# A change to a kernel

A Trainium2 kernel in Tile for eight cores. Each change is traced through the code before it is run; then its result is given, and at the end why.

## The inputs

From the reference program:

~~~python
kernel_name = 'mk_audio_tower_d2_tok_audfeat4096_r4_3700bc'
~~~

The reference program's inputs, by name, type and shape, before any split over the cores:

~~~text
x: bfloat16 [16, 64, 2048]
L0_tok_conv_in_w: bfloat16 [128, 64, 7]
L0_tok_dw_w: bfloat16 [128, 1, 5]
L0_tok_dw_b: bfloat16 [128]
L0_tok_pw_w: bfloat16 [128, 128, 1]
L0_tok_gn1_w: bfloat16 [128]
L0_tok_gn1_b: bfloat16 [128]
L0_tok_gn2_w: bfloat16 [128]
L0_tok_gn2_b: bfloat16 [128]
L0_attn_Wq: bfloat16 [4096, 1024]
L0_attn_Wk: bfloat16 [1024, 1024]
L0_attn_Wv: bfloat16 [1024, 1024]
L0_attn_Wo: bfloat16 [1024, 4096]
L0_ffn_route_w: bfloat16 [8, 1024]
L0_ffn_A: bfloat16 [8, 16, 1024]
L0_ffn_Bw: bfloat16 [8, 1024, 16]
L1_ffn_W: bfloat16 [1024, 1024]
L1_ffn_b: bfloat16 [1024]
L1_ffn_Wq: bfloat16 [256, 1024]
L1_ffn_Wk: bfloat16 [256, 1024]
L1_ffn_A: bfloat16 [8, 16, 1024]
L1_ffn_Bm: bfloat16 [8, 1024, 16]
~~~

## The kernel

This version passes the check below.

~~~python
import contextlib
import itertools
import ml_dtypes
import numpy as np
import concourse.bass as bass
import concourse.tile as tile
from concourse import mybir
from concourse.libnrt import PhysicalAddress, get_dma_mask_from_physical, logical_to_physical_core_id
F32 = mybir.dt.float32
BF = mybir.dt.bfloat16
I32 = mybir.dt.int32
U32 = mybir.dt.uint32
ALU = mybir.AluOpType
ACT = mybir.ActivationFunctionType
AX = mybir.AxisListType
GROUPS = [list(range(8))]
ALL = ("core_a", "core_b", "hbm")
EPS = 1e-5
RSQRT_MAGIC = 520030195.48
RSQRT_C0 = (0.5 * 0.5 ** (1.0 / 3.0)) ** (1.0 / 3.0)
D = 1024
def input_shard_spec():
    return {
        "x": (ALL, None, None),
        "L0_attn_Wq": (ALL, None),
        "L0_attn_Wk": (ALL, None),
        "L0_attn_Wv": (ALL, None),
        "L0_attn_Wo": (None, ALL),
        "L0_ffn_A": (ALL, None, None),
        "L0_ffn_Bw": (None, ALL, None),
        "L1_ffn_W": (ALL, None),
        "L1_ffn_Wq": (ALL, None),
        "L1_ffn_Wk": (ALL, None),
        "L1_ffn_A": (ALL, None, None),
        "L1_ffn_Bm": (None, ALL, None),
    }
def _consts():
    bf = ml_dtypes.bfloat16
    t = np.arange(128, dtype=np.float64)
    inv = 1.0 / 500000.0 ** (np.arange(0, 128, 2, dtype=np.float64) / 128)
    ang = np.concatenate([inv, inv])[:, None] * t[None, :]
    cos, sin = np.cos(ang) * 128.0 ** -0.25, np.sin(ang) * 128.0 ** -0.25
    sgn = np.where(np.arange(128) < 64, 1.0, -1.0)[:, None]
    sq = np.concatenate([np.eye(128), cos, sin * sgn], axis=1)
    n = np.arange(512)
    even, odd = np.arange(0, 512, 2), np.arange(1, 512, 2)
    cols = []
    for f in (even, odd):
        th = 2 * np.pi * ((n[:, None] * f[None, :]) % D) / D
        fc, fs = np.cos(th), np.sin(th)
        if f[0] == 0:
            fc[:, 0] = (-1.0) ** n
        cols += [fc, fs]
    fwd = np.concatenate(cols, axis=1).reshape(4, 128, D).transpose(1, 0, 2).reshape(128, 4 * D)
    lag = np.arange(1, 513)
    f = np.concatenate([even, odd])
    inv_c = np.cos(2 * np.pi * ((f[:, None] * lag[None, :]) % D) / D) * (2.0 / D)
    inv_c[0] = (-1.0) ** lag / D
    inv_c = inv_c.reshape(4, 128, 512).transpose(1, 0, 2).reshape(128, 2048)
    return sq.astype(bf), fwd.astype(bf), inv_c.astype(bf)
def kernel(tc, ins, outs):
    nc = tc.nc
    out = outs[0]
    sq_np, fwd_np, inv_np = _consts()
    sq_d = nc.inline_tensor(sq_np, name="c_sq")
    fwd_d = nc.inline_tensor(fwd_np, name="c_fwd")
    inv_d = nc.inline_tensor(inv_np, name="c_inv")
    zd = [nc.dram_tensor(f"zd{b}", [128 * 2048, 1], BF) for b in range(2)]
    with (
        tc.sbuf_pool(name="const", bufs=1) as cp,
        tc.sbuf_pool(name="big", bufs=1) as big,
        tc.sbuf_pool(name="src", bufs=1) as sp,
        tc.sbuf_pool(name="keep", bufs=1) as kp,
        tc.sbuf_pool(name="small", bufs=4) as sm,
        tc.psum_pool(name="ps", bufs=6) as pm,
        tc.psum_pool(name="pt", bufs=2) as pt,
    ):
        def psum():
            return pm.tile([128, 512], F32, name="m", tag="m")
        def psum_t():
            return pt.tile([128, 1024], BF, name="t", tag="t")
        def rsqrt_steps(z, v, neg_var=False):
            ve = sm.tile([128, 1], F32, name="ve")
            t = sm.tile([128, 1], F32, name="tt")
            if neg_var:
                nc.vector.tensor_scalar(ve[:], v, 0.0, EPS, ALU.min, ALU.subtract)
            else:
                nc.vector.tensor_scalar(ve[:], v, -1.0, EPS, ALU.mult, ALU.subtract)
            yield
            nc.vector.tensor_scalar(z[:].bitcast(I32), ve[:].bitcast(I32), -0.5, RSQRT_MAGIC, ALU.mult, ALU.add)
            yield
            c = RSQRT_C0
            for _ in range(2):
                nc.vector.scalar_tensor_tensor(t[:], z[:], ve[:], z[:], ALU.mult, ALU.mult)
                yield
                nc.vector.scalar_tensor_tensor(z[:], t[:], 3.0 * c * c, z[:], ALU.add, ALU.mult)
                yield
                c = 2.0 * c ** 3
        def rsqrt(v, neg_var=False):
            z = sm.tile([128, 1], F32, name="z")
            run(rsqrt_steps(z, v, neg_var))
            return z
        def run(*gens):
            live = list(gens)
            while live:
                live = [g for g in live if next(g, live) is not live]
        def transpose8(xn, dst3, both=False):
            for half in range(2):
                p = psum_t()
                for k in range(4):
                    c = half * 512 + k * 128
                    nc.tensor.transpose(p[:, k * 128:(k + 1) * 128], xn[:, c:c + 128], ident)
                copy = nc.scalar.copy if half and not both else nc.vector.tensor_copy
                copy(dst3[:, half * 4:half * 4 + 4, :], p[:, 0:512].rearrange("p (k t) -> p k t", k=4))
        x2t = kp.tile([128, 2, 2056], BF, name="x2t", tag="x2")
        nc.vector.memset(x2t[:, :, 0:4], 0.0)
        nc.vector.memset(x2t[:, :, 2048:2056], 0.0)
        warm = cp.tile([1, 2], F32, name="warm")
        nc.vector.memset(warm[:], 0.0)
        wz = kp.tile([128, 512], BF, name="wz", tag="pe", bufs=3)
        nc.gpsimd.memset(wz[:], 0.0)
        csq = cp.tile([128, 384], BF, name="csq")
        nc.sync.dma_start(csq[:, 0:128], sq_d[:, 0:128])
        wc = kp.tile([128, 64, 7], BF, name="wc", tag="qb", bufs=2)
        nc.scalar.dma_start(wc[:], ins["L0_tok_conv_in_w"][:, :, :])
        nc.sync.dma_start(x2t[0:64, 0, 3:2051], ins["x"][0, :, :])
        nc.scalar.dma_start(x2t[64:128, 0, 2:2050], ins["x"][0, :, :])
        pw = kp.tile([128, 128], BF, name="pw")
        nc.scalar.dma_start(pw[:], ins["L0_tok_pw_w"][:, :, 0])
        kvraw = kp.tile([128, 2, 1024], BF, name="kvraw", tag="v")
        nc.sync.dma_start(kvraw[:, 0, :], ins["L0_attn_Wk"][:, :])
        nc.scalar.dma_start(kvraw[:, 1, :], ins["L0_attn_Wv"][:, :])
        nc.sync.dma_start(x2t[0:64, 1, 3:2051], ins["x"][1, :, :])
        nc.scalar.dma_start(x2t[64:128, 1, 2:2050], ins["x"][1, :, :])
        nc.sync.dma_start(csq[:, 128:384], sq_d[:, 128:384])
        ident = csq[:, 0:128]
        cosT = csq[:, 128:256]
        sinS = csq[:, 256:384]
        dww = cp.tile([128, 5], BF, name="dww")
        nc.gpsimd.dma_start(dww[:], ins["L0_tok_dw_w"][:, 0, :])
        prm = cp.tile([128, 5], BF, name="prm")
        for i, nm in enumerate(["dw_b", "gn1_w", "gn1_b", "gn2_w", "gn2_b"]):
            nc.gpsimd.dma_start(prm[:, i:i + 1], ins[f"L0_tok_{nm}"][:].rearrange("(p o) -> p o", o=1))
        oT0 = sp.tile([128, 8192 // 2], BF, name="oT0", tag="oT0")
        qraw = oT0[:].rearrange("p (a f) -> p a f", a=4)
        for i in range(2):
            nc.sync.dma_start(qraw[:, 2 * i:2 * i + 2, :], ins["L0_attn_Wq"][i * 256:(i + 1) * 256, :].rearrange("(a p) f -> p a f", p=128))
        bw_raw = kp.tile([128, 2, 8, 16], BF, name="bw_raw")
        for i, nm in enumerate(["L0_ffn_Bw", "L1_ffn_Bm"]):
            nc.scalar.dma_start(bw_raw[:, i, :, :], ins[nm].rearrange("e o r -> o e r"))
        wraw = kp.tile([128, 1024], BF, name="wraw", tag="xn", bufs=2)
        nc.sync.dma_start(wraw[:], ins["L1_ffn_W"][:, :])
        fraw = kp.tile([128, 1024], BF, name="fraw", tag="xn", bufs=2)
        nc.gpsimd.dma_start(fraw[0:32, :], ins["L1_ffn_Wq"][:, :])
        nc.gpsimd.dma_start(fraw[32:64, :], ins["L1_ffn_Wk"][:, :])
        nc.gpsimd.dma_start(fraw[64:80, :], ins["L1_ffn_A"][0, :, :])
        nc.gpsimd.dma_start(fraw[80:96, :], ins["L0_ffn_A"][0, :, :])
        rw_raw = kp.tile([64, 128], BF, name="rw_raw")
        nc.scalar.dma_start(rw_raw[:], ins["L0_ffn_route_w"].rearrange("e (k p) -> (e k) p", p=128))
        prf = cp.tile([128, 5], F32, name="prf")
        ones = cp.tile([128, 128], F32, name="ones")
        nc.vector.memset(ones[:], 1.0 / 128.0)
        iota8 = cp.tile([128, 8], F32, name="iota8")
        nc.gpsimd.iota(iota8[:], pattern=[[1, 8]], base=0, channel_multiplier=0, allow_small_or_imprecise_dtypes=True)
        rowoff = cp.tile([128, 2], F32, name="rowoff")
        nc.gpsimd.iota(rowoff[:], pattern=[[1022, 2]], base=1, channel_multiplier=2048, allow_small_or_imprecise_dtypes=True)
        nc.gpsimd.tensor_copy(prf[:], prm[:])
        mA = big.tile([128, 10, 8, 128], BF, name="mA", tag="O0")
        oraw = mA[:, 6:10].rearrange("p a k o -> p (a k o)").rearrange("p (c d) -> p c d", c=8)
        mKV = mA[:, 0:2]
        mQ = mA[:, 2:6]
        mO = sp.tile([128, 4, 1024], BF, name="mO", tag="mO")
        mL = sp.tile([128, 2048], BF, name="mL", tag="mL")
        def wtrans(dst, raw, evac=None):
            p = psum_t()
            for k in range(8):
                nc.tensor.transpose(p[:, k * 128:(k + 1) * 128], raw(k), ident)
            done = lambda evac: evac(dst, p[:].rearrange("p (k o) -> p k o", k=8))
            return done(evac) if evac else done
        def sends(items):
            with tc.collective(replica_groups=GROUPS, shared_outs=[d for d, _ in items], sems=len(items)) as cc:
                incs = [
                    cc.remote_dma_broadcast_einops(d, s, remote_sem=sem, repeat="R p f -> S p R f")
                    for (d, s), sem in zip(items, cc.sems)
                ]
                for (d, _), sem, inc in zip(items, cc.sems, incs):
                    cc.wait_inc(sem, inc, acquire=[d])
        eKV = big.tile([128, 8, 2048], BF, name="eKV", tag="KV")
        eQ = [big.tile([128, 8, 2048], BF, name=f"eQ{i}", tag=f"Q{i}") for i in range(2)]
        eO = [None, None]
        def group_affine(mv, gamma, beta, s, bb, bias=None, idle=0):
            if bias is not None:
                nc.vector.tensor_tensor(mv[:, 0:1], mv[:, 0:1], bias, ALU.add)
                yield
            nc.vector.scalar_tensor_tensor(mv[:, 1:2], mv[:, 0:1], mv[:, 0:1], mv[:, 1:2], ALU.mult, ALU.add)
            p = psum_t()[:].bitcast(F32)
            for _ in range(idle):
                nc.tensor.matmul(p[:, 256:512], wz[:, 0:128], wz[:, 0:256], start=True, stop=True)
            nc.tensor.matmul(p[:, 0:2], ones[:], mv[:], start=True, stop=True)
            yield
            tot = sm.tile([128, 2], F32, name="tot")
            nc.vector.tensor_copy(tot[:], p[:, 0:2])
            yield
            var = sm.tile([128, 1], F32, name="var")
            nc.vector.scalar_tensor_tensor(var[:], tot[:, 0:1], tot[:, 0:1], tot[:, 1:2], ALU.mult, ALU.subtract)
            shift = sm.tile([128, 1], F32, name="shift")
            if bias is not None:
                nc.vector.tensor_tensor(shift[:], bias, tot[:, 0:1], ALU.subtract)
            else:
                nc.vector.tensor_scalar(shift[:], tot[:, 0:1], -1.0, None, ALU.mult)
            yield
            r = sm.tile([128, 1], F32, name="z")
            steps = rsqrt_steps(r, var[:], neg_var=True)
            next(steps)
            nc.vector.tensor_tensor(shift[:], shift[:], gamma, ALU.mult)
            yield
            yield from steps
            nc.vector.tensor_tensor(s[:], r[:], gamma, ALU.mult)
            nc.vector.scalar_tensor_tensor(bb[:], shift[:], r[:], beta, ALU.mult, ALU.add)
        h = [None, None]
        m0 = cp.tile([128, 2], F32, name="m0")
        one = cp.tile([128, 128], BF, name="one")
        nc.gpsimd.memset(one[:], 1.0)
        def conv1_mm(b, c, p):
            for m in range(4):
                nc.tensor.matmul(p[:], wcT[:, m, :], x2t[:, b, c * 512 + 2 * m:c * 512 + 2 * m + 512], start=(m == 0), stop=(m == 3))
        def affine_tiles():
            return sm.tile([128, 1], F32, name="gs"), sm.tile([128, 1], F32, name="gb")
        def conv1_gn(mv, s, bb):
            return group_affine(mv, prf[:, 1:2], prf[:, 2:3], s, bb)
        def conv1_pad(b):
            g = kp.tile([128, 2, 1028], BF, name=f"g{b}", tag=f"g{b}")
            nc.vector.memset(g[:, :, 0:1], 0.0)
            nc.vector.memset(g[:, :, 1025:1028], 0.0)
            return g
        def conv1_act(g, pc, s, bb, cs):
            for c in cs:
                nc.scalar.activation(
                    g[:, :, 256 * c + 1:256 * c + 257], pc[c][:].rearrange("p (t r) -> p r t", r=2),
                    ACT.Gelu, bias=bb[:], scale=s[:])
        def conv2_mm(g, c, p):
            for k in range(5):
                o = c * 512 + k // 2
                nc.tensor.matmul(p[:], w2[:, k, :], g[:, k % 2, o:o + 512], start=(k == 0), stop=(k == 4))
        def warmup(n):
            p = psum_t()[:].bitcast(F32)
            for _ in range(n):
                nc.tensor.matmul(p[:], wz[:, 0:128], wz[:], start=True, stop=True)
        def bn(st, i, p):
            nc.vector.bn_stats(st[:, i, :], p[:])
        def bn_sum(st, n):
            mv = sm.tile([128, 2], F32, name="mv")
            nc.vector.bn_aggr(mv[:], st[:, 0:n, :].rearrange("p a b -> p (a b)"))
            return mv
        def conv2_gn(mv, s, bb, idle=0):
            return group_affine(mv, prf[:, 3:4], prf[:, 4:5], s, bb, cbias[:], idle)
        def conv2_act(b, pc, s, bb):
            h[b] = kp.tile([128, 1024], F32, name=f"h{b}", tag=f"h{b}")
            for c in range(2):
                nc.scalar.activation(h[b][:, c * 512:(c + 1) * 512], pc[c][:], ACT.Gelu, bias=bb[:], scale=s[:])
        def norm(b, xn):
            sn = sm.tile([128, 2, 6], F32, name="sn")
            for c in range(2):
                nc.vector.bn_stats(sn[:, c, :], h[b][:, c * 512:(c + 1) * 512])
                yield
            mv = bn_sum(sn, 2)
            nc.gpsimd.tensor_copy(m0[:, b:b + 1], mv[:, 0:1])
            yield
            r = sm.tile([128, 1], F32, name="z")
            yield from rsqrt_steps(r, mv[:, 1:2])
            for c in range(2):
                cols = slice(c * 512, (c + 1) * 512)
                nc.vector.tensor_scalar(xn[:, cols], h[b][:, cols], mv[:, 0:1], r[:], ALU.subtract, ALU.mult)
        def qtrans(a, evac):
            wtrans(mQ[:, a], lambda k: qraw[:, a, k * 128:(k + 1) * 128], evac)
        def otrans(i, evac):
            wtrans(mO[:, i, :].rearrange("p (k o) -> p k o", k=8), lambda k: oraw[:, k, i * 128:(i + 1) * 128], evac)
        dve, act = nc.vector.tensor_copy, nc.scalar.copy
        PE_ORDER = {mybir.EngineType.PE}
        ORDERED = {mybir.EngineType.PE, mybir.EngineType.Activation, mybir.EngineType.DVE}
        kvv = eKV[:].rearrange("p r (a k d) -> p r a k d", a=2, k=8)
        lo, hi = slice(0, 64), slice(64, 128)
        turn = itertools.count()
        def rotate(dst, xb, add):
            k = next(turn) % 2
            xc, sw = tmp[:, 2 * k], tmp[:, 2 * k + 1]
            nc.vector.tensor_tensor(xc, xb, cosT.unsqueeze(1).to_broadcast([128, 4, 128]), ALU.mult)
            for src, to in ((lo, hi), (hi, lo)):
                nc.vector.tensor_tensor(sw[to], xb[src], sinS[src].unsqueeze(1).to_broadcast([64, 4, 128]), ALU.mult)
            add(dst, xc, sw, ALU.add)
        def rope_q(p):
            qb = kp.tile([128, 4, 128], BF, name="qb", tag="qb", bufs=2)
            nc.scalar.copy(qb[:], p[:].rearrange("p (a t) -> p a t", a=4))
            qr = kp.tile([128, 4, 128], BF, name="qr", tag="qr", bufs=6)
            return qr, lambda: rotate(qr[:], qb[:], nc.gpsimd.tensor_tensor)
        def kproj_mm(p, b, j, heads):
            for i in heads:
                for k in range(8):
                    nc.tensor.matmul(p[:, i * 128:(i + 1) * 128], kvv[:, 4 * j + i, 0, k, :], xnT[:, k, b * 128:(b + 1) * 128], start=(k == 0), stop=(k == 7))
        def kproj_out(p):
            kb = kp.tile([128, 4, 128], BF, name="kb", tag="qb", bufs=2)
            nc.scalar.copy(kb[:], p[:].rearrange("p (a t) -> p a t", a=4))
            return kb
        def kproj(b, j):
            p = psum()
            kproj_mm(p, b, j, range(4))
            return kproj_out(p)
        def krope(b, j, kb):
            rotate(kr[:, 4 * j:4 * j + 4, b * 128:(b + 1) * 128], kb[:], nc.vector.tensor_tensor)
        def vproj(b, j):
            p = psum()
            for k in range(8):
                nc.tensor.matmul(p[:].rearrange("p (r d) -> p r d", r=4), xnT[:, k, b * 128:(b + 1) * 128], kvv[:, 4 * j:4 * j + 4, 1, k, :], start=(k == 0), stop=(k == 7))
            nc.scalar.copy(v[:, b, 4 * j:4 * j + 4, :], p[:].rearrange("p (r d) -> p r d", r=4))
        def qproj(n, gp):
            i, gq = divmod(n, 2)
            qv = eQ[i // 2][:].rearrange("p r (a k d) -> p r a k d", a=2, k=8)
            p = psum()
            for j in range(2):
                for k in range(8):
                    nc.tensor.matmul(p[:, j * 256:(j + 1) * 256], qv[:, 4 * gq + 2 * gp + j, i % 2, k, :], xnT[:, k, :], start=(k == 0), stop=(k == 7))
            return p
        def scores(n, b, parts):
            gq = n % 2
            ps = psum()
            for j in range(4):
                sl = slice(2 * (j % 2) + b, 2 * (j % 2) + b + 1)
                nc.tensor.matmul(ps[:, j * 128:(j + 1) * 128], parts[j // 2][:, sl, :].rearrange("p a t -> p (a t)"), kr[:, 4 * gq + j, b * 128:(b + 1) * 128], start=True, stop=True)
            nm = sm.tile([128, 4], F32, name="nm")
            nc.vector.tensor_reduce(nm[:], ps[:].rearrange("p (j t) -> p j t", j=4), axis=AX.X, op=ALU.max, negate=True)
            return ps, nm
        def exps(ps, nm):
            pe = kp.tile([128, 4, 128], BF, name="pe", tag="pe", bufs=3)
            su = sm.tile([128, 4], F32, name="su")
            for j in range(4):
                nc.scalar.activation(pe[:, j, :], ps[:, j * 128:(j + 1) * 128], ACT.Exp, bias=nm[:, j:j + 1], accum_out=su[:, j:j + 1])
            return pe, su
        def normalize(b, pe, su):
            nc.vector.reciprocal(su[:], su[:])
            if not b:
                for j in range(4):
                    nc.vector.tensor_scalar(pe[:, j, :], pe[:, j, :], su[:, j:j + 1], None, ALU.mult)
            else:
                nc.gpsimd.tensor_tensor(pe[:], pe[:], su[:].unsqueeze(2).to_broadcast([128, 4, 128]), ALU.mult)
        def ptrans(pe):
            pp = psum_t()
            for j in range(4):
                nc.tensor.transpose(pp[:, j * 128:(j + 1) * 128], pe[:, j, :], ident)
            peT = kp.tile([128, 4, 128], BF, name="peT", bufs=2)
            nc.vector.tensor_copy(peT[:], pp[:, 0:512].rearrange("p (j t) -> p j t", j=4))
            return peT
        def av(n, b, peT, pv=None):
            i, gq = divmod(n, 2)
            pv = pv or psum()
            for j in range(4):
                nc.tensor.matmul(pv[:, j * 128:(j + 1) * 128], v[:, b, 4 * gq + j, :], peT[:, j, :], start=True, stop=True)
            nc.scalar.copy(oT[b][:, i, 4 * gq:4 * gq + 4, :], pv[:].rearrange("p (j t) -> p j t", j=4))
        def omm(p, b, c, heads, blocks=range(4), whole=True):
            for j in blocks:
                if heads[0] == (0, 0):
                    d = 512 * c + 128 * j
                    nc.tensor.matmul(p[:, j * 128:(j + 1) * 128], h0c[b][:, d:d + 128], ident, start=(j == 0 or not whole), stop=False, skip_group_check=whole)
            for i, g in heads:
                ov = eO[i // 2][:].rearrange("p r (a d) -> p r a d", a=2)
                for j in blocks:
                    d = 512 * c + 128 * j
                    nc.tensor.matmul(p[:, j * 128:(j + 1) * 128], ov[:, g, i % 2, d:d + 128], oT[b][:, i, g, :], start=False, stop=(i == 3 and g == 7), skip_group_check=whole)
        def xt_tile(b):
            x2 = kp.tile([128, 2, 8, 128], BF, name=f"xt{b}", tag=f"g{b}")
            return x2[:, 0], x2[:, 1].rearrange("p (a k) t -> p a (k t)", a=2)
        def absorb(b, k):
            xt, ab, pz, pr, ss = state[b]
            nc.tensor.matmul(pr[:, 128:137], xt[:, k, :], rT[:, :, k], start=(k == 0), stop=(k == 7), skip_group_check=True)
            nc.tensor.matmul(pz[k // 4][:, k % 4 * 128:(k % 4 + 1) * 128], xt[:, k, :], ident, start=(k % 4 == 0), stop=False, skip_group_check=True)
            nc.tensor.matmul(pr[:, 0:128].rearrange("p (r e) -> p r e", r=8), xt[:, k, :], lx[:, :, k, 80:96], start=False, stop=(k == 7), skip_group_check=True)
            for i, (lo_, hi_) in enumerate(((0, 512), (0, 384), (384, 512))):
                if k == (3, 6, 7)[i]:
                    nc.scalar.activation(junk[b][:, lo_:hi_], pz[i > 0][:, lo_:hi_], ACT.Square, accum_out=ss[:, i:i + 1])
            if k > 3:
                for i, op in enumerate((ALU.add, ALU.subtract)):
                    nc.gpsimd.tensor_tensor(ab[:, i, (k - 4) * 128:(k - 3) * 128], xt[:, k - 4, :], xt[:, k, :], op)
        def open_state(b):
            xt, ab = xt_tile(b) if b else xt0
            state[b] = xt, ab, [psum() for _ in range(2)], psum(), sm.tile([128, 3], F32, name="ss3")
        def oproj(b):
            open_state(b)
            xt = state[b][0]
            todo = [divmod(k, 8) for k in range(32)]
            for k in range(8):
                if k % 4 == 0:
                    p = psum()
                for q in range(2):
                    omm(p, b, k // 4, todo[16 * q:16 * q + 16], [k % 4], whole=False)
                    if q == 0 and k:
                        absorb(b, k - 1)
                    if q == 0:
                        yield 1.2, 0.0
                evac = nc.scalar.copy if k % 2 == 0 else nc.vector.tensor_copy
                evac(xt[:, k, :], p[:, k % 4 * 128:(k % 4 + 1) * 128])
                yield 1.1, 0.0
        with tc.manual_schedule(engines=ORDERED):
            nc.scalar.activation(warm[:, 1:2], warm[:, 0:1], ACT.Gelu)
            pwarm = psum()
            for _ in range(5):
                nc.tensor.matmul(pwarm[:], wz[:, 0:128], wz[:], start=True, stop=True)
            wcp = kp.tile([128, 4, 2, 64], BF, name="wcp", tag="pe", bufs=3)
            nc.vector.memset(wcp[:, 3, 1, :], 0.0)
            wcv = wc[:].rearrange("p c k -> p k c")
            nc.vector.tensor_copy(wcp[:, 0:3, :, :], wcv[:, 0:6, :].rearrange("p (m k) c -> p m k c", k=2))
            nc.vector.tensor_copy(wcp[:, 3, 0, :], wcv[:, 6, :])
            wcT = kp.tile([128, 4, 128], BF, name="wcT", tag="pe", bufs=3)
            pwt = psum_t()
            for m in range(4):
                nc.tensor.transpose(pwt[:, m * 128:(m + 1) * 128], wcp[:, m, :, :].rearrange("p k c -> p (k c)"), ident)
            nc.vector.tensor_copy(wcT[:], pwt[:, 0:512].rearrange("p (m o) -> p m o", m=4))
            st = [[sm.tile([128, 4, 6], F32, name="st") for _ in range(2)] for _ in range(2)]
            p0 = [psum() for _ in range(4)]
            p1 = [psum() for _ in range(2)]
            for c in range(4):
                conv1_mm(0, c, p0[c])
                bn(st[0][0], c, p0[c])
            wtrans(mKV[:, 0], lambda k: kvraw[:, 0, k * 128:(k + 1) * 128], act)
            s0 = affine_tiles()
            gn = conv1_gn(bn_sum(st[0][0], 4), *s0)
            next(gn)
            wtrans(mKV[:, 1], lambda k: kvraw[:, 1, k * 128:(k + 1) * 128], act)
            pwt = psum_t()
            nc.tensor.transpose(pwt[:, 0:128], pw[:], ident)
            pwT = kp.tile([128, 128], BF, name="pwT")
            act(pwT[:], pwt[:, 0:128])
            w2 = kp.tile([128, 5, 128], BF, name="w2")
            for k in range(5):
                nc.gpsimd.tensor_scalar(w2[:, k, :], pwT[:], dww[:, k:k + 1], 1.0, ALU.mult, ALU.mult)
            for c in range(2):
                conv1_mm(1, c, p1[c])
            run(gn)
            g0, g1 = conv1_pad(0), conv1_pad(1)
            conv1_act(g0, p0, *s0, range(4))
            pcb = psum_t()[:].bitcast(F32)
            nc.tensor.matmul(pcb[:, 0:1], pwT[:], prm[:, 0:1], start=True, stop=True)
            cbias = cp.tile([128, 1], F32, name="cbias")
            act(cbias[:], pcb[:, 0:1])
            qtrans(0, act)
            for c in range(2):
                bn(st[1][0], c, p1[c])
            nc.vector.memset(oraw[:, :, 0:1], 0.0)
            for j in range(2):
                nc.sync.dma_start(oraw[:, 4 * j:4 * j + 4, :], ins["L0_attn_Wo"][j * 512:(j + 1) * 512, :].rearrange("(c p) d -> p c d", p=128))
            q0 = [psum() for _ in range(2)]
            p1 += [psum() for _ in range(2)]
            for c in range(2):
                conv2_mm(g0, c, q0[c])
                bn(st[0][1], c, q0[c])
            qtrans(1, act)
            t0 = affine_tiles()
            gn = conv2_gn(bn_sum(st[0][1], 2), *t0, idle=4)
            next(gn)
            next(gn)
            for c in (2, 3):
                conv1_mm(1, c, p1[c])
            run(gn)
            for c in (2, 3):
                bn(st[1][0], c, p1[c])
            conv2_act(0, q0, *t0)
            qtrans(2, act)
            sends([(eKV[:], mKV.rearrange("p a k d -> p (a k d)")), (eQ[0][:], mQ[:, 0:2].rearrange("p a k d -> p (a k d)"))])
            warmup(4)
            s1 = affine_tiles()
            gn = conv1_gn(bn_sum(st[1][0], 4), *s1)
            wtrans(mL[:, 0:1024].rearrange("p (k o) -> p k o", k=8), lambda k: wraw[:, k * 128:(k + 1) * 128], act)
            xn0 = kp.tile([128, 1024], BF, name="xn", tag="xn", bufs=2)
            nrm = norm(0, xn0)
            next(gn)
            next(nrm)
            warmup(9)
            run(nrm, gn)
            conv1_act(g1, p1, *s1, (0,))
            xnT = kp.tile([128, 8, 256], BF, name="xnT", tag="xnT")
            transpose8(xn0[:], xnT[:, :, 0:128], both=True)
            conv1_act(g1, p1, *s1, (1, 2, 3))
            kr = kp.tile([128, 8, 256], BF, name="kr", tag="g0")
            tmp = kp.tile([128, 4, 4, 128], BF, name="tmp", tag="g1")
            v = kp.tile([128, 2, 8, 128], BF, name="v", tag="v")
            pk = psum()
            kproj_mm(pk, 0, 0, (0, 1))
            q1 = [psum() for _ in range(2)]
            for c in range(2):
                conv2_mm(g1, c, q1[c])
                bn(st[1][1], c, q1[c])
            kproj_mm(pk, 0, 0, (2, 3))
            kk = kproj_out(pk)
            t1 = affine_tiles()
            gn = conv2_gn(bn_sum(st[1][1], 2), *t1)
            qtrans(3, act)
            sends([(eQ[1][:], mQ[:, 2:4].rearrange("p a k d -> p (a k d)"))])
            next(gn)
            next(gn)
            kk2 = kproj(0, 1)
            run(gn)
            pwt = psum_t()
            for k in range(8):
                nc.tensor.transpose(pwt[:, k * 96:(k + 1) * 96], fraw[0:96, k * 128:(k + 1) * 128], ident[0:96, 0:96])
            conv2_act(1, q1, *t1)
            act(mL[:, 1024:1792], pwt[:, 0:768])
            vproj(0, 0)
            otrans(0, act)
            otrans(1, act)
            vproj(0, 1)
            xn1 = kp.tile([128, 1024], BF, name="xn", tag="xn", bufs=2)
            run(norm(1, xn1))
            transpose8(xn1[:], xnT[:, :, 128:256], both=True)
            nc.scalar.activation(warm[:, 1:2], warm[:, 0:1], ACT.Exp)
            krope(0, 0, kk)
            krope(0, 1, kk2)
        with tc.manual_schedule(engines=PE_ORDER):
            k10 = kproj(1, 0)
            k11 = kproj(1, 1)
            krope(1, 0, k10)
            otrans(2, act)
            otrans(3, act)
            krope(1, 1, k11)
            h0c = [kp.tile([128, 1024], BF, name="h0c", tag="xn", bufs=2) for _ in range(2)]
            for b in range(2):
                nc.gpsimd.tensor_scalar(h0c[b][:], h[b][:], m0[:, b:b + 1], None, ALU.subtract)
            eO[0] = big.tile([128, 8, 2048], BF, name="eO0", tag="O0")
            sends([(eO[0][:], mO[:, 0:2].rearrange("p a d -> p (a d)"))])
            parts = {n: [None, None] for n in range(8)}
            for gp in range(2):
                parts[0][gp], turn_q = rope_q(qproj(0, gp))
                turn_q()
            pwt = psum_t()
            for i in range(2):
                nc.tensor.transpose(pwt[:, i * 128:(i + 1) * 128], bw_raw[:, i, :, :].rearrange("p e r -> p (e r)"), ident)
            nc.tensor.transpose(pwt[:, 256:320], rw_raw[:], ident[0:64, 0:64])
            act(mL[:, 1792:2048], pwt[:, 0:256])
            rT = cp.tile([128, 9, 8], BF, name="rT")
            nc.gpsimd.memset(rT[:, 8, :], -1.0 / D)
            act(rT[:, 0:8, :], pwt[:, 256:320].rearrange("p (e k) -> p e k", e=8))
            for j in range(2):
                vproj(1, j)
            eO[1] = big.tile([128, 8, 2048], BF, name="eO1", tag="KV")
            sends([(eO[1][:], mO[:, 2:4].rearrange("p a d -> p (a d)"))])
            for gp in range(2):
                parts[1][gp], turn_q = rope_q(qproj(1, gp))
                if not gp:
                    turn_q()
            oT1 = kp.tile([128, 4, 8, 128], BF, name="oT1", tag="x2")
            oTa = sp.tile([128, 4, 8, 128], BF, name="oTa", tag="oT0")
            oT = [oTa, oT1]
            state = [None, None]
        with tc.manual_schedule(engines=ORDERED):
            peT = None
            po = [None, None]
            for n in range(8):
                raw = [scores(n, b, parts[n]) for b in range(2)]
                pes = [exps(*r) for r in raw]
                if turn_q:
                    turn_q()
                turn_q = turn_q0 = None
                if n < 6:
                    p = qproj(n + 2, 0)
                    parts[n + 2][0], turn_q0 = rope_q(p)
                    p = qproj(n + 2, 1)
                else:
                    c = n - 6
                    po[c] = psum()
                    todo = [(i, g) for i in range(2) for g in range(8)]
                    omm(po[c], 0, c, todo[:12])
                for b in range(2):
                    normalize(b, *pes[b])
                if turn_q0:
                    turn_q0()
                peT_ = []
                for b in range(2):
                    if peT:
                        av(n - 1, b, peT[b], psum_t()[:].bitcast(F32) if n > 5 else None)
                    if n < 6 and not b:
                        parts[n + 2][1], turn_q = rope_q(p)
                    peT_.append(ptrans(pes[b][0]))
                    if n > 5 and not b:
                        omm(po[c], 0, c, todo[12:])
                peT = peT_
                if n == 1:
                    eL = big.tile([128, 8, 2048], BF, name="eL", tag="Q0")
                    sends([(eL[:], mL[:])])
            omm(po[0], 0, 0, [(2, g) for g in range(8)])
            for b in range(2):
                av(7, b, peT[b], psum_t()[:].bitcast(F32))
            omm(po[1], 0, 1, [(2, g) for g in range(8)])
            xt0 = xt_tile(0)
            for c in range(2):
                omm(po[c], 0, c, [(3, g) for g in range(8)])
                dve(xt0[0][:, 4 * c:4 * c + 4, :], po[c][:].rearrange("p (k t) -> p k t", k=4))
        tbl = big.tile([128, 16, 1024], BF, name="tbl", tag="Q1")
        brow = kp.tile([128, 1024], BF, name="brow", tag="xnT")
        nc.sync.dma_start(brow[:], ins["L1_ffn_b"][:].rearrange("(o d) -> o d", o=1).to_broadcast([128, 1024]))
        nc.sync.dma_start(tbl[:, 0:4, :], fwd_d[:, :].rearrange("p (k f) -> p k f", k=4))
        nc.sync.dma_start(tbl[:, 4:6, :], inv_d[:, :].rearrange("p (k f) -> p k f", k=2))
        itab = tbl[:, 4:6, :].rearrange("p a (j f) -> p (a j) f", j=2)
        lbf = tbl[:, 6, :].rearrange("p (a f) -> p a f", a=2)
        pats0 = tbl[:, 7:10, :]
        zrow = [tbl[:, 12 + b, :] for b in range(2)]
        junk = [tbl[:, 14 + b, :] for b in range(2)]
        lw = eL[:, :, 0:1024].rearrange("p r (k o) -> p r k o", k=8)
        lx = eL[:, :, 1024:1792].rearrange("p r (k o) -> p r k o", k=8)
        lb0 = eL[:, :, 1792:1920]
        lb1 = eL[:, :, 1920:2048]
        def square_sum(b, x, bias=0.0):
            ss = sm.tile([128, 1], F32, name="ss")
            nc.scalar.activation(junk[b], x, ACT.Square, bias=bias, accum_out=ss[:])
            return ss
        def inv_var(ss, scale=1.0):
            r2 = sm.tile([128, 1], F32, name="r2")
            nc.vector.tensor_scalar(r2[:], ss[:], 1.0 / (D * scale), EPS / scale, ALU.mult, ALU.add)
            nc.vector.reciprocal(r2[:], r2[:])
            return r2
        def inv_std(ss):
            ve = sm.tile([128, 1], F32, name="var")
            nc.vector.tensor_scalar(ve[:], ss[:], -1.0 / D, None, ALU.mult)
            return rsqrt(ve[:], neg_var=True)
        def experts_T(wh):
            hT = kp.tile([128, 128], BF, name="hT", tag="peT", bufs=2)
            p = psum_t()
            nc.tensor.transpose(p[:, 0:128], wh, ident)
            nc.vector.tensor_copy(hT[:], p[:, 0:128])
            return hT
        def late(b):
            if not b:
                open_state(b)
                for k in range(7):
                    absorb(b, k)
            absorb(b, 7)
            xt, ab, pz, pr, ss = state[b]
            nmp = sm.tile([128, 1], F32, name="nmp")
            nc.vector.tensor_copy(nmp[:], pr[:, 136:137])
            lg = sm.tile([128, 8], F32, name="lg")
            nc.vector.scalar_tensor_tensor(lg[:], wsum[:, 128:136], nmp[:], pr[:, 128:136], ALU.mult, ALU.add)
            m8 = sm.tile([128, 8], F32, name="m8")
            i8 = sm.tile([128, 8], U32, name="i8")
            nc.vector.max(m8[:], lg[:])
            nc.vector.max_index(i8[:], m8[:], lg[:])
            hot = sm.tile([128, 8], F32, name="hot")
            nc.vector.tensor_tensor(hot[:], iota8[:], i8[:, 0:1].to_broadcast([128, 8]), ALU.is_equal)
            ah = kp.tile([128, 128], F32, name="ah", tag="qb", bufs=2)
            nc.vector.scalar_tensor_tensor(ah[:], wsum[:, 0:128], nmp[:], pr[:, 0:128], ALU.mult, ALU.add)
            s2 = sm.tile([128, 1], F32, name="s2")
            nc.vector.tensor_scalar(s2[:], ss[:, 0:1], ss[:, 1:2], 1.0 / D, ALU.add, ALU.mult)
            nc.vector.scalar_tensor_tensor(s2[:], nmp[:], nmp[:], s2[:], ALU.mult, ALU.subtract)
            r2 = sm.tile([128, 1], F32, name="r2")
            nc.vector.scalar_tensor_tensor(r2[:], ss[:, 2:3], 1.0 / D, s2[:], ALU.mult, ALU.subtract)
            nc.vector.tensor_scalar(r2[:], r2[:], 0.0, EPS, ALU.max, ALU.add)
            nc.vector.reciprocal(r2[:], r2[:])
            tw = sm.tile([128, 1], F32, name="tw")
            nc.vector.tensor_tensor(tw[:], m8[:, 0:1], r2[:], ALU.mult)
            wh = kp.tile([128, 8, 16], BF, name="wh", tag="qr", bufs=6)
            nc.vector.scalar_tensor_tensor(wh[:], ah[:].rearrange("p (e r) -> p e r", e=8), tw[:], hot[:].unsqueeze(2).to_broadcast([128, 8, 16]), ALU.mult, ALU.mult)
            yield 0.3 if b else 1.6, 1.7
            hT = experts_T(wh[:].rearrange("p e r -> p (e r)"))
            yield 0.1, 0.4
            z = zrow[b]
            zrows = zd[b][:, :].rearrange("(p n) o -> p (n o)", p=128).rearrange("p (a f) -> p a f", a=2)
            def fold(i):
                p = psum()
                for k in range(4):
                    nc.tensor.matmul(p[:, k * 128:(k + 1) * 128], lbf[:, i, k * 128:(k + 1) * 128], hT[:], start=True, stop=True)
                nc.vector.tensor_tensor(ab[:, i, :], ab[:, i, :], p[:], ALU.add)
            fold(0)
            for c in range(2):
                cols = slice(c * 512, (c + 1) * 512)
                nc.tensor.matmul(pz[c][:].rearrange("p (r o) -> p r o", r=4), hT[:], lb0[:, 4 * c:4 * c + 4, :], start=False, stop=True, skip_group_check=True)
                nc.scalar.activation(z[:, cols], pz[c][:], ACT.Identity, bias=nmp[:])
                nc.scalar.dma_start(zrows[:, :, cols], z[:, cols].unsqueeze(1).to_broadcast([128, 2, 512]))
                if not c:
                    fold(1)
            p = psum()
            nc.tensor.matmul(p[:, 0:1], hT[:], lbm[:], start=True, stop=True)
            mean = cp.tile([128, 1], F32, name=f"mean{b}")
            nc.vector.scalar_tensor_tensor(mean[:], p[:, 0:1], nmp[:], m0[:, b:b + 1], ALU.subtract, ALU.add)
            yield 1.2, 0.0
            pw2 = kp.tile([128, 512], BF, name="pw2", tag="qr", bufs=6)
            for i in range(2):
                p = psum()
                for j in range(4):
                    f0 = i * 512 + j * 128
                    for k in range(4):
                        nc.tensor.matmul(p[:, j * 128:(j + 1) * 128], tbl[:, k, f0:f0 + 128], ab[:, i, k * 128:(k + 1) * 128], start=(k == 0), stop=(k == 3))
                sq = sqt[:, b, i, :]
                nc.scalar.square(sq, p[:])
                nc.vector.tensor_tensor(pw2[:, i * 256:(i + 1) * 256], sq[:, 0:256], sq[:, 256:512], ALU.add)
                yield 1.05, 1.1 * i
            ss = square_sum(b, z)
            p = psum()
            for j in range(4):
                nc.tensor.matmul(p[:], pw2[:, j * 128:(j + 1) * 128], itab[:, j, :], start=(j == 0), stop=(j == 3))
            m8 = sm.tile([128, 8], F32, name="m8")
            i8 = sm.tile([128, 8], U32, name="i8")
            nc.vector.max(m8[:], p[:, 0:511])
            nc.vector.max_index(i8[:], m8[:], p[:, 0:511])
            io = sm.tile([128, 6], U32, name="io")
            nc.vector.tensor_scalar(io[:, 0:2], i8[:, 0:2], rowoff[:, 0:1], None, ALU.add)
            nc.vector.tensor_scalar(io[:, 3:5], i8[:, 0:2], -1.0, rowoff[:, 1:2], ALU.mult, ALU.add)
            pat = pats[b]
            def gather(k, to, op=ALU.bypass):
                nc.gpsimd.indirect_dma_start(pat[:, to, :], None, zd[b][:, :], bass.IndirectOffsetOnAxis(ap=io[:, k:k + 1], axis=0), compute_op=op)
            gather(0, 0)
            gather(1, 1)
            far = sm.tile([128, 2], F32, name="far")
            nc.vector.tensor_scalar(far[:, 0:1], i8[:, 2:3], -1.0, 511.0, ALU.mult, ALU.add)
            nc.vector.tensor_copy(far[:, 1:2], p[:, 511:512])
            nc.vector.scalar_tensor_tensor(far[:, 0:1], far[:, 1:2], m8[:, 2:3], far[:, 0:1], ALU.is_gt, ALU.mult)
            nc.vector.tensor_scalar(io[:, 2:3], i8[:, 2:3], far[:, 0:1], rowoff[:, 0:1], ALU.add, ALU.add)
            gather(2, 2)
            gather(3, 0, ALU.add)
            gather(4, 1, ALU.add)
            r2 = inv_var(ss)
            r = inv_std(ss)
            v = sm.tile([128, 6], F32, name="v6")
            nc.vector.tensor_copy(v[:, 0:1], ss[:])
            nc.vector.tensor_tensor(v[:, 1:2], m8[:, 2:3], far[:, 1:2], ALU.max)
            nc.vector.tensor_copy(v[:, 2:6].rearrange("p (s k) -> p s k", s=2), m8[:, 0:2].unsqueeze(1).to_broadcast([128, 2, 2]))
            nm = sm.tile([128, 1], F32, name="nm1")
            nc.vector.tensor_reduce(nm[:], v[:], axis=AX.X, op=ALU.max, negate=True)
            nc.vector.tensor_tensor(nm[:], nm[:], r2[:], ALU.mult)
            ew = sm.tile([128, 6], F32, name="ew")
            sw = sm.tile([128, 1], F32, name="sw")
            nc.scalar.activation(ew[:], v[:], ACT.Exp, bias=nm[:], scale=r2[:], accum_out=sw[:])
            nc.vector.reciprocal(sw[:], sw[:])
            nc.vector.tensor_tensor(sw[:], sw[:], r[:], ALU.mult)
            nc.vector.tensor_scalar(ew[:], ew[:], sw[:], None, ALU.mult)
            nc.vector.tensor_scalar(ew[:, 0:1], ew[:, 0:1], 1.0, None, ALU.add)
            dg = dgt[:, b]
            for k in range(4):
                nc.vector.tensor_scalar(dg[:, k, :], ident, ew[:, k:k + 1], None, ALU.mult)
            yield 1.1, 3.5
            pT = [psum() for _ in range(2)]
            for k in range(4):
                src = (z, pat[:, 2, :], pat[:, 0, :], pat[:, 1, :])[k]
                for d in range(8):
                    nc.tensor.matmul(pT[d // 4][:, (d % 4) * 128:(d % 4 + 1) * 128], src[:, d * 128:(d + 1) * 128], dg[:, k, :], start=(k == 0 and d % 4 == 0), stop=(k == 3), skip_group_check=True)
                if k < 3:
                    yield 0.53, (0.0, 2.6, 0.45)[k]
            for half in range(2):
                cp_ = nc.scalar.copy if half else nc.vector.tensor_copy
                cp_(xt[:, half * 4:half * 4 + 4, :], pT[half][:].rearrange("p (k t) -> p k t", k=4))
            yield 0.53, 0.8
            p = psum_t()
            for k in range(8):
                nc.tensor.transpose(p[:, k * 128:(k + 1) * 128], xt[:, k, :], ident)
            ss = square_sum(b, p[:])
            if b:
                nc.vector.scalar_tensor_tensor(h[b][:], p[:], mean[:], brow[:], ALU.add, ALU.add)
            else:
                nc.scalar.activation(h[b][:], p[:], ACT.Identity, bias=mean[:])
                nc.gpsimd.tensor_tensor(h[b][:], h[b][:], brow[:], ALU.add)
            yield 0.53, 0.0
            p = psum()
            for k in range(8):
                nc.tensor.matmul(p[:].rearrange("p (r o) -> p r o", r=8), xt[:, k, :], lx[:, :, k, 0:64], start=(k == 0), stop=(k == 7))
                if k == 3:
                    yield 1.05, 0.0
            p3 = p[:].rearrange("p (r a o) -> p r a o", r=8, a=2)
            q = kp.tile([128, 8, 32], F32, name="q", tag="qb", bufs=2)
            nc.scalar.copy(q[:], p3[:, :, 0, :])
            nc.vector.tensor_tensor(q[:], q[:], p3[:, :, 1, :], ALU.mult)
            s = sm.tile([128, 8], F32, name="s8")
            nc.vector.tensor_reduce(s[:], q[:], axis=AX.X, op=ALU.add)
            nm = sm.tile([128, 1], F32, name="nm1")
            nc.vector.tensor_reduce(nm[:], s[:], axis=AX.X, op=ALU.max, negate=True)
            r2 = inv_var(ss, 1.0 / float(np.sqrt(32.0)))
            nc.vector.tensor_tensor(nm[:], nm[:], r2[:], ALU.mult)
            su = sm.tile([128, 1], F32, name="su1")
            nc.scalar.activation(s[:], s[:], ACT.Exp, bias=nm[:], scale=r2[:], accum_out=su[:])
            nc.vector.reciprocal(su[:], su[:])
            pa = psum()
            for k in range(8):
                nc.tensor.matmul(pa[:, 0:128].rearrange("p (r o) -> p r o", r=8), xt[:, k, :], lx[:, :, k, 64:80], start=(k == 0), stop=(k == 7))
            wh = kp.tile([128, 8, 16], BF, name="wh", tag="qr", bufs=6)
            nc.vector.scalar_tensor_tensor(wh[:], pa[:, 0:128].rearrange("p (e r) -> p e r", e=8), su[:], s[:].unsqueeze(2).to_broadcast([128, 8, 16]), ALU.mult, ALU.mult)
            r = inv_std(ss)
            yield 1.6, 0.0
            pw_ = [psum() for _ in range(2)]
            pv = [t[:].rearrange("p (r o) -> p r o", r=4) for t in pw_]
            def dense(c, ks):
                for k in ks:
                    nc.tensor.matmul(pv[c], xt[:, k, :], lw[:, 4 * c:4 * c + 4, k, :], start=(k == 0), stop=False)
            def finish(c):
                nc.tensor.matmul(pv[c], hT[:], lb1[:, 4 * c:4 * c + 4, :], start=False, stop=True)
                nc.vector.scalar_tensor_tensor(obt[:, b, c, :], pw_[c][:], r[:], h[b][:, c * 512:(c + 1) * 512], ALU.mult, ALU.add)
            dense(0, range(4))
            yield 1.05, 0.0
            dense(0, range(4, 8))
            yield 1.05, 0.0
            hT = experts_T(wh[:].rearrange("p e r -> p (e r)"))
            dense(1, range(2))
            finish(0)
            yield 0.9, 0.0
            dense(1, range(2, 4))
            yield 0.5, 0.0
            dense(1, range(4, 8))
            finish(1)
            yield 1.3, 0.0
        ov = out[:, :, :].rearrange("(r two) s d -> two s r d", two=2)
        def send_out(cc, b):
            for arm in tc.SwitchCoreId([mybir.EngineType.Pool, mybir.EngineType.SP], n=128):
                me = arm.logical % 8
                ids = [logical_to_physical_core_id(arm.logical - me + r, 0) for r in range(8)]
                masks = [get_dma_mask_from_physical(i, ids[0]) for i in ids]
                root = PhysicalAddress.from_phys(ids[0])
                if not me:
                    cc.wait_entry_barrier(synchronizes=[ogt[:]])
                    if not b:
                        seen = sm.tile([1, 2], BF, name="seen")
                        nc.sync.dma_start(seen[:], pats[1][0:1, 1, 0:2])
                for c in range(2):
                    cols = slice(c * 512, (c + 1) * 512)
                    if me:
                        cc.remote_dma(ogt[:, b, c, me, :], obt[:, b, c, :], remote_sem=cc.sems[2 * b + c], local_sem=None,
                                      pid=root.pnc, routing_id=root.rid, dma_engine_mask=masks[me])
                    else:
                        nc.sync.dma_start(ov[b][:, 0, cols], obt[:, b, c, :])
                        cc.wait_inc(cc.sems[2 * b + c], sum(bin(m).count("1") for m in masks[1:]), acquire=[ogt[:, b, c]])
                        nc.sync.dma_start(ov[b][:, 1:8, cols], ogt[:, b, c, 1:8])
        with contextlib.ExitStack() as stack:
            stack.enter_context(tc.manual_schedule(engines=PE_ORDER))
            sqt = sp.tile([128, 2, 2, 512], F32, name="sqt", tag="mO")
            dgt = sp.tile([128, 2, 4, 128], BF, name="dgt", tag="mL")
            obt = kp.tile([128, 2, 2, 512], BF, name="obt", tag="v")
            lbs = sm.tile([128, 1], F32, name="lbs")
            nc.vector.tensor_reduce(lbs[:], lb0, axis=AX.XY, op=ALU.add)
            lbm = cp.tile([128, 1], BF, name="lbm")
            nc.vector.tensor_scalar(lbm[:], lbs[:], 1.0 / D, None, ALU.mult)
            nc.vector.tensor_scalar(lb0, lb0, lbm[:], None, ALU.subtract)
            for i, op in enumerate((ALU.add, ALU.subtract)):
                nc.gpsimd.tensor_tensor(lbf[:, i, :].rearrange("p (r o) -> p r o", r=4), lb0[:, 0:4, :], lb0[:, 4:8, :], op)
            wsum = cp.tile([128, 136], F32, name="wsum")
            p = psum()
            for k in range(8):
                nc.tensor.matmul(p[:, 0:128].rearrange("p (r e) -> p r e", r=8), one[:], lx[:, :, k, 80:96], start=(k == 0), stop=False, skip_group_check=True)
                nc.tensor.matmul(p[:, 128:136], one[:], rT[:, 0:8, k], start=False, stop=(k == 7), skip_group_check=True)
            nc.scalar.copy(wsum[:], p[:, 0:136])
            o1, l0, l1 = oproj(1), late(0), late(1)
            now, live, pats, done_o = 0.0, {"l0": 0.6}, [pats0], False
            gens = {"l0": l0, "l1": l1}
            steps, ended = {"l0": 0, "l1": 0}, []
            while live or not done_o:
                ready = [k for k in ("l1", "l0") if k in live and live[k] <= now and (done_o or steps[k] < 6)]
                if not ready and not done_o:
                    st = next(o1, None)
                    if st is None:
                        done_o = True
                        live["l1"] = now + 0.4
                        pats.append(big.tile([128, 3, 1024], BF, name="pats", tag="O0"))
                        ogt = big.tile([128, 2, 2, 8, 512], BF, name="ogt", tag="KV")
                        cc = stack.enter_context(tc.collective(replica_groups=GROUPS, shared_outs=[ogt[:]], sems=4))
                    else:
                        now += st[0]
                    continue
                k = ready[0] if ready else min(live, key=live.get)
                now = max(now, live[k])
                with tc.high_priority(offset=400) if k == "l1" and steps[k] < 3 else contextlib.nullcontext():
                    st = next(gens[k], None)
                if st is None:
                    del live[k]
                    ended.append(int(k[1]))
                else:
                    now += st[0]
                    live[k] = now + st[1]
                    steps[k] += 1
                if ended and (steps["l1"] > 5 or "l1" not in live):
                    for e in ended:
                        send_out(cc, e)
                    ended = []
~~~

## The check

Each version is built for the chip and then run in the instruction-level simulator with its race detector on. The run must end, and the outputs must be finite and agree with the reference within bounds. A version can fail by a data race, a semaphore race, a deadlock, NaN or inf, wrong values, a read of memory that it has not written, or a refusal by the build. The simulator fills memory that was never written with NaN and refuses most reads of bytes that still belong to an earlier tile. Tile gives a tile its slot at its first write; tiles of one tag take their slots in the order in which the code first writes them, while other ready work may be reordered; a deadlock over slots is found when the kernel is built.

## Change 1, to the kernel above

~~~diff
--- before.py
+++ after.py
@@ -386,9 +386,9 @@
             open_state(b)
             xt = state[b][0]
             todo = [divmod(k, 8) for k in range(32)]
+            ps = [psum() for _ in range(2)]
             for k in range(8):
-                if k % 4 == 0:
-                    p = psum()
+                p = ps[k % 2]
                 for q in range(2):
                     omm(p, b, k // 4, todo[16 * q:16 * q + 16], [k % 4], whole=False)
                     if q == 0 and k:
~~~

### Trace

1. The diff has two places, both in `oproj`. `ps = [psum() for _ in range(2)]` makes two tiles of tag "m" (pool `ps`, bufs=6, one 2 KiB bank each) before the loop. `p = ps[k % 2]` replaces `if k % 4 == 0: p = psum()`. The column index `k % 4 * 128` and the evacuation are unchanged.

2. Values. ps[0] takes k=0,2,4,6 at column blocks 0,2,0,2; ps[1] takes k=1,3,5,7 at blocks 1,3,1,3. Each block opens with `start=(j == 0 or not whole)`, which is True here. By the Trainium skill's PSUM page a first_mm clears the bits of the bank, not its data. Could that break a neighbouring sum? Block k ends (32 heads over q=0,1) and is evacuated before k+2 opens in that bank. No sum is cut in half, and k=4 overwrites block 0, which `evac` for k=0 already read.

3. Same-bank access by PE and an evacuating engine: within one tile Tile orders these, and across tiles the banks differ. Alternating banks removes a wait here.

4. Lifetimes. Formerly the first tile lived k=0..3 and the second k=4..7, so oproj held one slot apart from its state tiles. Now ps[0] lives from k=0 to the evacuation of k=6 and ps[1] from k=1 to k=7. Does the tag still fit in six slots, given that oproj(1) interleaves with late(0)?

5. At loop entry the `po` tiles were read out by `dve`, and the wsum tile is released by `nc.scalar.copy(wsum[:], ...)`. Its release needs no later PE work. So the count starts at 0.

6. Loop by hand, `live = {"l0": 0.6}`:
 - now=0: l0 not ready; o1 runs k=0, q=0: ps[0] first written. Held 1. now=1.2.
 - l0 ready: step 0 calls `open_state(0)` and absorbs 0..7: pr0, pz0[0], pz0[1] written. Held 4. The last read of pr0 is in `ah`, in this step, so it frees: held 3. yield 1.6, 1.7: now=2.8, l0 due 4.5.
 - o1: k=0, q=1 and evac; now=3.9. ps[0] stays held for k=2,4,6.
 - o1: k=1, q=0: `omm` first writes ps[1] (held 4), then `absorb(b, 0)` first writes pr1 and pz1[0] (held 6). now=5.1.
 - l0 due 4.5: step 1, `experts_T`, of the PSUM pools uses only `pt`. now=5.2, due 5.6.
 - o1: k=1, q=1 and evac; now=6.3.
 - l0 due 5.6: step 2 runs `fold(0)`, whose `p = psum()` needs a seventh slot.

7. Can any of the six free before that matmul?
 - ps[0] is next used by k=2, and ps[1] by k=3, both later on PE.
 - pz0[0] and pz0[1] await `matmul(pz[c]..., hT[:], lb0..., stop=True)`, which the code issues after fold(0).
 - pr1 and pz1[0] await absorb(1) onwards.
 All six need PE instructions standing after fold(0)'s matmul.

8. Could PE run past it? The block is entered with `tc.manual_schedule(engines=PE_ORDER)`, where PE_ORDER is {PE}, so PE keeps the traced order. The `high_priority` wrapper applies only to l1 and does not reach l0. fold(0)'s first matmul thus waits on releases that stand behind it.

9. Cross-check with the passing code: at the same point it held one oproj tile, pz0[0], pz0[1], pr1 and pz1[0], which is 5; fold(0) takes the sixth. fold(1) comes after pz0[0]'s reader, so it fits. The old count reaches 6 exactly, consistent with a pass; the new one is 7.

10. Remaining places: the pool's size is unchanged, so there is no space refusal; no new operand kind appears; every evacuated column was written by its own k. Nothing else is met earlier.

11. Weighing: the values and bank order hold, but the slot cycle at fold(0) follows from a static trace order and does not depend on timing. The forecast is a slot deadlock on tag "m", found when the kernel is built.

Verdict before the run: it deadlocks (chance of passing: 4 in 100).

### Result

The version deadlocked.

~~~text
concourse.bass_interp.DeadlockException: Deadlock detected!
Tile ogt_2525 (needed by I-2526, InstRemoteDMABroadcastHostgenTriggerAnt from kernel.py::854) is waiting for a slot of tag 'KV' of pool 'big' (bufs=1); all of that tag's slots are held by eO1_894.
Tile m_2167 (needed by I-2168, InstMatmult from kernel.py::665) is waiting for a slot of tag 'm' (without tag= or offset=, a tile's tag is its name) of pool 'ps' (bufs=6); all of that tag's slots are held by m_2024, m_2026, m_2028, m_2029, m_2047, m_2048.
If the tiles on a line above must be live at the same time, raise bufs= for their tag or give some of them another tag.
Core 0, ins I-2169, InstMatmult from kernel.py::665 deadlocked waiting for instruction I-2168, InstMatmult from kernel.py::665 to start in instruction I-2169
Core 0, ins I-2170, InstMatmult from kernel.py::665 deadlocked waiting for instruction I-2169, InstMatmult from kernel.py::665 to start in instruction I-2170
Core 0, ins I-2172, InstTensorTensor from kernel.py::666 deadlocked waiting for instruction I-2169, InstMatmult from kernel.py::665 to complete in instruction I-2172
Core 0, ins I-2172, InstTensorTensor from kernel.py::666 deadlocked waiting for instruction I-2170, InstMatmult from kernel.py::665 to complete in instruction I-2172
Core 0, ins I-2172, InstTensorTensor from kernel.py::666 deadlocked waiting for instruction I-2168, Inst
~~~

## Trying a fix

Steps 6 to 9 found this. m_2167 is fold(0)'s tile; the six holders are pz0[0], pz0[1], pr1, pz1[0], ps[0] and ps[1]. The ogt_2525 line follows: eO1_894 still awaits the blocked oproj matmuls. Each k needs its own tile, freed by its evacuation.

~~~diff
--- before.py
+++ after.py
@@ -387,7 +387,6 @@
             xt = state[b][0]
             todo = [divmod(k, 8) for k in range(32)]
-            ps = [psum() for _ in range(2)]
             for k in range(8):
-                p = ps[k % 2]
+                p = psum()
                 for q in range(2):
                     omm(p, b, k // 4, todo[16 * q:16 * q + 16], [k % 4], whole=False)
~~~

Successive blocks still use separate tiles, but none is held between blocks. At fold(0) four are held and it takes a fifth; no point in the traced order needs more than the original code. If all six slots are busy, a block waits only for an evacuation whose matmuls stand before it. Every block starts its own sum and reads only its own columns. The remaining risk is a changed order of non-PE work meeting another slot cycle, which is small. Chance of passing: 93 in 100.

The patched version passed the check.

The pass confirms that freeing each block's tile at its evacuation breaks the slot cycle; it was not run on a chip. The patch cures the fault for the check and gives up the fixed two-tile alternation: blocks k and k+1 have separate tiles, but not necessarily separate banks. "Each k needs its own tile" is too strong, since the passing kernel's `if k % 4 == 0:` served four blocks with one.

## Why change 1 failed

The check's slot rule decides: a tile takes a slot of its tag at its first write, and pool `ps` has `bufs=6`. A wait for a slot cannot end if every holder's release stands behind it in the fixed PE order. Before the change, `if k % 4 == 0:` kept a single oproj tile live at a time, so `fold(0)` found the sixth slot.

On a chip. The build stops while the instructions are being ordered, so no program exists and nothing reaches a chip.

The trace in hindsight. The forecast was right. Step 6 decided it, running the clock through 1.2, 2.8, 3.9, 5.1, 5.2 and 6.3 to six held tiles before `fold(0)`. Steps 7 and 8 close the cycle through the fixed PE order. Recounted from the yields, these times and counts agree, as does step 9's five plus one for the earlier kernel.

The failing run settles the demand for a seventh slot. Which printed id belongs to which of the `ps`, `pz` and `pr` tiles is an inference, since the message prints no such names. The trace did not foresee the wait for tag 'KV'; it is likely a consequence, and the patched version passed with no edit to that tag.

To carry over. When a change makes PSUM tiles live longer inside interleaved generators under a fixed PE order, run the interleaving and count the live tiles of that tag at each first write of a tile, in changed and unchanged code alike, against bufs. Where the count exceeds bufs, check whether some holder can be released without any work that stands behind that write.
